# A change to a kernel

A Trainium2 kernel in Tile for eight cores. Each change is traced through the code before it is run; then its result is given, and at the end why.

## The inputs

From the reference program:

~~~python
kernel_name = 'mk_perceiver_d1_seqx_r4_191c13'
~~~

The reference program's inputs, by name, type and shape, before any split over the cores:

~~~text
x: bfloat16 [128, 32, 1024]
ctx_1024: bfloat16 [128, 257, 256]
mask_SxS2_ff0: bfloat16 [32, 257]
L0_attn_Lambda_ri: bfloat16 [64, 2]
L0_attn_p_ri: bfloat16 [64, 2]
L0_attn_q_ri: bfloat16 [64, 2]
L0_attn_Vc_ri: bfloat16 [64, 64, 2]
L0_attn_Ct_ri: bfloat16 [1, 64, 2]
L0_attn_Bp: bfloat16 [64, 1]
L0_attn_D: bfloat16 [1]
L0_attn_log_step: bfloat16 [1]
L0_ffn_A_w: bfloat16 [512, 1024]
L0_ffn_B_w: bfloat16 [1024, 512]
L0_ffn_Wq_w: bfloat16 [16, 1024]
L0_ffn_keys: bfloat16 [64, 16]
~~~

## The kernel

This version passes the check below.

~~~python
import numpy as np
import ml_dtypes
import concourse.bass as bass
import concourse.tile as tile
from concourse import mybir
A = mybir.AluOpType
F = mybir.ActivationFunctionType
AX = mybir.AxisListType
f32 = mybir.dt.float32
bf16 = mybir.dt.bfloat16
PSUM = bass.MemoryType.PSUM
NB = 16
NT = 4
EPS = 1e-5
def input_shard_spec():
    c = ("core_a", "core_b", "hbm")
    return {"x": (c, None, None), "ctx_1024": (c, None, None)}
def _consts():
    p = np.arange(128)
    ident = np.eye(128)
    onehot = (np.arange(256)[None, :] % 32 == p[:, None] % 32).astype(float)
    col = np.arange(32)
    indk = np.zeros((128, 4, 2, 32))
    for bi in range(4):
        for h in range(2):
            indk[:, bi, h, :] = col[None, :] == (bi * 8 + h * 4 + p[:, None] // 32)
    cb = np.concatenate([ident, onehot, indk.reshape(128, 256), np.kron(np.eye(4), np.eye(32)[::-1])], axis=1)
    k = np.arange(1024)
    phi = np.pi * k / 1024
    cos2 = np.cos(phi).reshape(2, 512)
    sin2 = np.sin(phi).reshape(2, 512)
    cosn = np.repeat(cos2, 64, axis=0)
    sinn = np.repeat(sin2, 64, axis=0)
    kk = 128 * np.arange(8)[None, :] + p[:, None]
    cosc = np.cos(np.pi * kk / 1024)
    ph = 2 * np.pi * kk[:, None, :] * (np.arange(8)[None, :, None] + 0.5) / 1024
    er, ei = np.cos(ph), np.sin(ph)
    e = np.zeros((128, 2, 8, 2, 8))
    e[:, 0, :, 0, :] = er
    e[:, 0, :, 1, :] = -ei
    e[:, 1, :, 0, :] = ei
    e[:, 1, :, 1, :] = er
    ang = 2 * np.pi * np.outer(p, p) / 128
    dc = np.cos(ang) / 1024
    ds = -np.sin(ang) / 1024
    eye2 = np.zeros((128, 128))
    eye2[:64, :64] = np.eye(64)
    eye2[:64, 64:] = np.eye(64)
    cf = np.concatenate([cosn, sinn, cosc, e.reshape(128, 256), dc, ds, eye2], axis=1)
    return cb.astype(ml_dtypes.bfloat16), cf.astype(np.float32)
def kernel(tc, ins, outs):
    nc = tc.nc
    V, S, T, G = nc.vector, nc.scalar, nc.tensor, nc.gpsimd
    x, ctx, mask = ins["x"], ins["ctx_1024"], ins["mask_SxS2_ff0"]
    out = outs[0]
    cb_np, cf_np = _consts()
    cb_d = nc.inline_tensor(cb_np, name="const_b")
    cf_d = nc.inline_tensor(cf_np, name="const_f")
    from contextlib import ExitStack
    with ExitStack() as es:
        sb1 = es.enter_context(tc.tile_pool(name="sb1", bufs=1))
        sb2 = es.enter_context(tc.tile_pool(name="sb2", bufs=2))
        sb3 = es.enter_context(tc.tile_pool(name="sb3", bufs=3))
        psc = es.enter_context(tc.tile_pool(name="psc", bufs=1, space=PSUM))
        pmm = es.enter_context(tc.tile_pool(name="pmm", bufs=2, space=PSUM))
        pff = es.enter_context(tc.tile_pool(name="pff", bufs=2, space=PSUM))
        p1 = es.enter_context(tc.tile_pool(name="p1", bufs=1, space=PSUM))
        dr = es.enter_context(tc.tile_pool(name="dr", bufs=1, space=bass.MemoryType.DRAM))
        every = sb1.tile([128, 8, NT, 1024], bf16, name="every")
        xf = x[:, :, :].flatten_outer_dims()
        xt = [sb1.tile([128, 1024], bf16, name=f"x{t}") for t in range(NT)]
        cn = []
        def load_ctx(t, parts):
            c = sb1.tile([128, 4, 2, 256], bf16, name=f"ctx{t}", tag="cx", bufs=3)
            cn.append(c)
            n = 4 // parts
            for i in range(parts):
                nc.sync.dma_start(
                    out=c[:, i * n:(i + 1) * n].rearrange("p b c f -> p b (c f)"),
                    in_=ctx[t * 4 + i * n:t * 4 + (i + 1) * n, 0:256, :].rearrange("b (p c) f -> p b (c f)", c=2))
        prm_b = sb1.tile([64, 6], bf16, name="prm_b")
        lam_b = sb1.tile([64, 2], bf16, name="lam_b")
        vc_b = sb1.tile([64, 64, 2], bf16, name="vc_b")
        bp_b = sb1.tile([64, 64], bf16, name="bp_b")
        ls_b = sb1.tile([64, 1], bf16, name="ls_b")
        d_b = sb1.tile([1, 1], bf16, name="d_b")
        cb = sb1.tile([128, 768], bf16, name="cb")
        cf = sb1.tile([128, 1672], f32, name="cf")
        warm = sb1.tile([1, 1], f32, name="warm")
        V.memset(warm[:], 0.0)
        S.activation(warm[:], warm[:], F.Exp)
        nhalf = sb1.tile([128, 1], f32, name="nhalf")
        V.memset(nhalf[:], -0.5)
        nc.sync.dma_start(out=xt[0][:], in_=xf[0:128, :])
        nc.scalar.dma_start(out=cb[:], in_=cb_d[:, :])
        nc.scalar.dma_start(out=vc_b[:], in_=ins["L0_attn_Vc_ri"][:, :, :])
        load_ctx(0, 4)
        nc.scalar.dma_start(out=bp_b[:], in_=ins["L0_attn_Bp"][:, :].rearrange("n o -> o n").broadcast_to([64, 64]))
        nc.scalar.dma_start(out=prm_b[:, 0:2], in_=ins["L0_attn_Ct_ri"][0, :, :])
        nc.scalar.dma_start(out=prm_b[:, 2:4], in_=ins["L0_attn_q_ri"][:, :])
        nc.scalar.dma_start(out=prm_b[:, 4:6], in_=ins["L0_attn_p_ri"][:, :])
        nc.sync.dma_start(out=lam_b[:], in_=ins["L0_attn_Lambda_ri"][:, :])
        nc.sync.dma_start(out=ls_b[:], in_=ins["L0_attn_log_step"][:].unsqueeze(0).broadcast_to([64, 1]))
        nc.sync.dma_start(out=d_b[:], in_=ins["L0_attn_D"][:].unsqueeze(0))
        ident = cb[:, 0:128]
        onehot = cb[:, 128:384]
        flip = cb[:, 640:768]
        indk = cb[:, 384:640].rearrange("p (b h c) -> p b h c", b=4, h=2)
        mrep = sb1.tile([128, 257], bf16, name="mrep")
        nc.sync.dma_start(out=mrep[:], in_=mask[:, :].unsqueeze(0).broadcast_to([4, 32, 257]))
        ctl = sb1.tile([NB, 256], bf16, name="ctl")
        nc.sync.dma_start(out=ctl[:], in_=ctx[:, 256, :])
        v256 = sb1.tile([32, NT, 33], bf16, name="v256")
        V.memset(v256[:], 1.0)
        for t in range(NT):
            nc.sync.dma_start(
                out=v256[:, t, 0:32],
                in_=ctx[t * 4:t * 4 + 4, 256, :].rearrange("b (g d) -> b g d", d=32))
        nc.sync.dma_start(out=cf[:], in_=cf_d[:, :])
        a_n = sb1.tile([128, 4, 1024], bf16, name="a_n")
        b_n = sb1.tile([128, 8, 512], bf16, name="b_n")
        wq = sb1.tile([16, 1024], bf16, name="wq")
        ky = sb1.tile([64, 16], bf16, name="ky")
        nc.sync.dma_start(out=xt[1][:], in_=xf[128:256, :])
        load_ctx(1, 1)
        nc.sync.dma_start(out=a_n[:], in_=ins["L0_ffn_A_w"][:, :].rearrange("(j p) m -> p j m", p=128))
        nc.sync.dma_start(out=wq[:], in_=ins["L0_ffn_Wq_w"][:, :])
        nc.sync.dma_start(out=ky[:], in_=ins["L0_ffn_keys"][:, :])
        nc.sync.dma_start(out=b_n[:], in_=ins["L0_ffn_B_w"][:, :].rearrange("(j p) m -> p j m", p=128))
        for t in range(2, NT):
            nc.sync.dma_start(out=xt[t][:], in_=xf[t * 128:(t + 1) * 128, :])
            load_ctx(t, 1)
        v33 = [sb1.tile([128, 4, 2, 8, 33], bf16, name=f"v33_{t}") for t in range(2)]
        for t in range(2):
            V.memset(v33[t][:, :, :, :, 32:33], 1.0)
        ones = sb1.tile([128, 1], bf16, name="ones")
        V.memset(ones[:], 1.0)
        mz = sb1.tile([128, 32], bf16, name="mz")
        V.memset(mz[:], 0.0)
        mrows = [sb1.tile([128, 128], bf16, name=f"mrow{i}") for i in range(2)]
        for m in mrows:
            V.memset(m[:], 0.0)
        crow = sb1.tile([128, 1024], bf16, name="crow")
        V.memset(crow[:], 0.0)
        V.tensor_copy(mz[0:32, :], mrep[0:32, 256:257].broadcast_to([32, 32]))
        ptl = p1.tile([128, 2, NB], bf16, name="ptl", tag="tr")
        for h in range(2):
            T.transpose(ptl[:, h], ctl[:, h * 128:(h + 1) * 128], ident[0:NB, 0:NB])
        k256 = sb1.tile([128, 2, NB], bf16, name="k256")
        V.tensor_copy(k256[:], ptl[:])
        kd = sb1.tile([128, NT, 4, 2, 32], bf16, name="kd")
        vd = sb1.tile([32, 2, 4, 8, 33], bf16, name="vd")
        def tails(t):
            for h in range(2):
                G.tensor_tensor(
                    kd[:, t, :, h, :], indk[:, :, h, :],
                    k256[:, h, t * 4:t * 4 + 4].unsqueeze(2).broadcast_to([128, 4, 32]), A.mult)
            G.tensor_tensor(
                vd[:, t % 2].rearrange("p b g e -> p (b g) e"),
                ident[0:32, 0:32].unsqueeze(2).broadcast_to([32, 32, 33]),
                v256[:, t, :].unsqueeze(1).broadcast_to([32, 32, 33]), A.mult)
        def rstd_of(mv, name, scale=1.0):
            ve = sb3.tile([128, 2], f32, name=name, tag="rstd")
            if scale == 1.0:
                V.tensor_scalar(ve[:, 0:1], mv[:, 1:2], EPS, None, A.add)
            else:
                V.tensor_scalar(ve[:, 0:1], mv[:, 1:2], EPS, scale, A.add, A.mult)
            G.tensor_tensor(ve[:, 1:2], ve[:, 0:1], nhalf[:], A.pow)
            return ve[:, 1:2]
        def stats(src, name):
            st = sb3.tile([128, 2, 6], f32, name=name + "s", tag="bst")
            for i in range(2):
                V.bn_stats(st[:, i], src[:, i * 512:(i + 1) * 512])
            mv = sb3.tile([128, 2], f32, name=name + "m", tag="bmv")
            V.bn_aggr(mv[:], st[:])
            return mv
        xp, qT, et, kT, ex, an, x1T = {}, {}, {}, {}, {}, {}, {}
        qs = {}
        def q_stats(t):
            mv = stats(xt[t], f"q{t}")
            rs = rstd_of(mv, f"qr{t}", 32.0)
            xp[t] = sb2.tile([128, 2, 4, 4, 32], bf16, name="xp")
            for h in range(2):
                G.tensor_copy(xp[t][:, h], xt[t][:, h * 512:(h + 1) * 512].rearrange("p (g r d) -> p r g d", g=4, r=4))
            qs[t] = (mv, rs)
        def q_norm(t):
            mv, rs = qs[t]
            qn = sb2.tile([128, 1024], bf16, name="qn", bufs=1)
            V.tensor_scalar(qn[:], xp[t][:].rearrange("p h r g d -> p (h r g d)"), mv[:, 0:1], rs, A.subtract, A.mult)
            qs[t] = qn
        def q_trans(t):
            pq = p1.tile([128, 2, 4, 128], bf16, name="pq", tag="tr")
            qv = qs[t][:].rearrange("p (h r k) -> p h r k", h=2, r=4)
            for h in range(2):
                for r in range(4):
                    T.transpose(pq[:, h, r], qv[:, h, r], ident)
            qT[t] = sb2.tile([128, 2, 4, 128], bf16, name="qT")
            S.copy(qT[t][:], pq[:])
        def q_tail(t):
            pe = p1.tile([32, 128], f32, name="pe", tag="tr")
            T.matmul(pe[:], lhsT=mz[:], rhs=onehot[:, 0:128], start=True, stop=False)
            for bi in range(4):
                for h in range(2):
                    T.matmul(pe[:].rearrange("p (r s) -> p r s", r=4), lhsT=kd[:, t, bi, h, :],
                             rhs=qT[t][:, h, :, bi * 32:bi * 32 + 32], start=False, stop=(bi == 3 and h == 1))
            et[t] = sb2.tile([32, 128], bf16, name="et")
            S.activation(et[t][:], pe[:], F.Exp)
        def keys(i):
            t, bi = divmod(i, 4)
            pk = p1.tile([128, 2, 256], bf16, name="pk", tag="tr")
            for h in range(2):
                for c in range(2):
                    T.transpose(pk[:, h, c * 128:(c + 1) * 128], cn[t][:, bi, c, h * 128:(h + 1) * 128], ident)
            kT[i] = sb2.tile([128, 2, 256], bf16, name="kT")
            V.tensor_copy(kT[i][:], pk[:])
            G.tensor_copy(v33[t % 2][:, bi, :, :, 0:32], cn[t][:, bi].rearrange("p c (g d) -> p c g d", d=32))
        def scores(i, gp):
            t, bi = divmod(i, 4)
            ps = psc.tile([128, 2, 2, 2, 128], f32, name="ps")
            for c in range(2):
                for g2 in range(2):
                    lo = 32 * (2 * gp + g2)
                    T.matmul(ps[:, g2, :, c, :], lhsT=mrep[lo:lo + 32, c:256:2],
                             rhs=onehot[lo:lo + 32, :].rearrange("p (h k) -> p h k", h=2),
                             start=(c == 0), stop=False, skip_group_check=True)
            for c in range(2):
                for h in range(2):
                    for g2 in range(2):
                        lo = 32 * (2 * gp + g2)
                        T.matmul(ps[:, g2, h, c, :].rearrange("p (r s) -> p r s", r=4),
                                 lhsT=kT[i][lo:lo + 32, h, c * 128:(c + 1) * 128],
                                 rhs=qT[t][lo:lo + 32, h, :, bi * 32:bi * 32 + 32],
                                 start=False, stop=(c == 1 and h == 1), skip_group_check=True)
            e = sb3.tile([128, 2, 2, 2, 128], bf16, name="e", bufs=3)
            S.activation(e[:], ps[:], F.Exp)
            ex[i, gp] = e
        def values(i):
            t, bi = divmod(i, 4)
            pv = p1.tile([128, 8, 33], f32, name="pv", tag="pv")
            T.matmul(pv[:], lhsT=et[t][:], rhs=vd[:, t % 2, bi], start=True, stop=False, skip_group_check=True)
            for gp in range(2):
                for g2 in range(2):
                    for h in range(2):
                        g = h * 4 + gp * 2 + g2
                        for c in range(2):
                            T.matmul(pv[:, g, :], lhsT=ex[i, gp][:, g2, h, c, :], rhs=v33[t % 2][:, bi, c, g, :],
                                     start=False, stop=(gp == 1 and g2 == 1 and h == 1 and c == 1),
                                     skip_group_check=True)
            rc = sb3.tile([128, 8], f32, name="rc")
            V.reciprocal(rc[:], pv[:, :, 32])
            an[i] = sb1.tile([128, 8, 32], bf16, name=f"an{bi}", tag=f"an{bi}", bufs=2)
            V.tensor_tensor(an[i][:], pv[:, :, 0:32], rc[:].unsqueeze(2).broadcast_to([128, 8, 32]), A.mult)
        toep = sb1.tile([128, 1024], bf16, name="toep")
        def s4_gen():
            cosn, sinn = cf[:, 0:512], cf[:, 512:1024]
            cosc = cf[:, 1024:1032]
            ec = cf[:, 1032:1288].rearrange("p (o i) -> p o i", o=16)
            dc, ds = cf[:, 1288:1416], cf[:, 1416:1544]
            eye2 = cf[0:64, 1544:1672]
            w = sb1.tile([64, 128], f32, name="s4w")
            G.tensor_tensor(w[:].rearrange("p (c j) -> p c j", c=2),
                            vc_b[:].rearrange("p j c -> p c j"),
                            bp_b[:].unsqueeze(1).broadcast_to([64, 2, 64]), A.mult)
            X = sb1.tile([64, 2, 2], f32, name="s4X")
            Y = sb1.tile([64, 2, 2], f32, name="s4Y")
            V.tensor_reduce(Y[:, 0, :], w[:].rearrange("p (c j) -> p c j", c=2), AX.X, A.add)
            G.tensor_copy(X[:], prm_b[:, 0:4].rearrange("p (a c) -> p a c", a=2))
            G.tensor_copy(Y[:, 1, :], prm_b[:, 4:6])
            prm = sb1.tile([64, 20], f32, name="prm")
            t1 = sb1.tile([64, 2, 2, 2], f32, name="s4t1")
            t2 = sb1.tile([64, 2, 2, 2], f32, name="s4t2")
            for i, tt in ((0, t1), (1, t2)):
                G.tensor_tensor(tt[:].rearrange("p a b c -> p a (b c)"),
                                X[:, :, i:i + 1].broadcast_to([64, 2, 4]),
                                Y[:].rearrange("p b c -> p (b c)").unsqueeze(1).broadcast_to([64, 2, 4]), A.mult)
            vm = prm[:, 0:16].rearrange("p (m a b c) -> p m a b c", m=2, a=2, b=2)
            G.tensor_tensor(vm[:, 0, :, :, 0], t1[:, :, :, 0], t2[:, :, :, 1], A.add)
            G.tensor_tensor(vm[:, 0, :, :, 1], t1[:, :, :, 1], t2[:, :, :, 0], A.subtract)
            G.tensor_copy(vm[:, 1, :, :, 0], vm[:, 0, :, :, 1])
            G.tensor_scalar(vm[:, 1, :, :, 1], vm[:, 0, :, :, 0], -1.0, None, A.mult)
            G.tensor_scalar(prm[:, 16:17], lam_b[:, 0:1], -1.0, None, A.mult)
            G.tensor_copy(prm[:, 17:18], lam_b[:, 1:2])
            ex = sb1.tile([64, 1], f32, name="s4ex")
            S.activation(ex[:], ls_b[:], F.Exp, scale=-1.0)
            G.tensor_scalar(prm[:, 18:19], ex[:], 2.0, None, A.mult)
            yield
            pp = pmm.tile([128, 19], f32, name="pp", tag="mm")
            T.matmul(pp[:], lhsT=eye2, rhs=prm[:, 0:19], start=True, stop=True)
            pm = sb1.tile([128, 19], f32, name="pm")
            V.tensor_copy(pm[:], pp[:])
            a = sb1.tile([128, 512], f32, name="s4a")
            b = sb1.tile([128, 512], f32, name="s4b")
            c = sb1.tile([128, 512], f32, name="s4c")
            d = sb1.tile([128, 512], f32, name="s4d")
            V.tensor_scalar(a[:], cosn, pm[:, 16:17], None, A.mult)
            V.tensor_scalar(c[:], cosn, pm[:, 17:18], None, A.mult)
            V.scalar_tensor_tensor(b[:], sinn, pm[:, 18:19], c[:], A.mult, A.subtract)
            G.tensor_tensor(c[:], a[:], a[:], A.mult)
            V.tensor_tensor(d[:], b[:], b[:], A.mult)
            V.tensor_tensor(d[:], d[:], c[:], A.add)
            V.reciprocal(c[:], d[:])
            G.tensor_tensor(a[:], a[:], c[:], A.mult)
            V.tensor_tensor(b[:], b[:], c[:], A.mult)
            yield
            ts = sb1.tile([128, 8, 8], f32, name="s4ts")
            for h in range(2):
                pt = pmm.tile([128, 4, 8], f32, name="pt", tag="mm")
                lo = 64 * h
                for cc in range(4):
                    T.matmul(pt[:, cc, :], lhsT=a[lo:lo + 64, cc * 128:(cc + 1) * 128], rhs=pm[lo:lo + 64, 0:8],
                             start=(cc == 0), stop=False, skip_group_check=True)
                    T.matmul(pt[:, cc, :], lhsT=b[lo:lo + 64, cc * 128:(cc + 1) * 128], rhs=pm[lo:lo + 64, 8:16],
                             start=False, stop=(cc == 3), skip_group_check=True)
                V.tensor_copy(ts[:, h * 4:h * 4 + 4, :], pt[:])
            z = sb1.tile([128, 12, 8], f32, name="s4z")
            def tx(i, c):
                return ts[:, :, 2 * i + c]
            def m(o, p, q, op=A.mult):
                G.tensor_tensor(z[:, o], p, q, op)
            m(0, tx(3, 0), cosc)
            G.tensor_scalar(z[:, 0], z[:, 0], 1.0, None, A.add)
            m(1, tx(3, 1), cosc)
            m(2, z[:, 0], z[:, 0])
            m(3, z[:, 1], z[:, 1])
            m(2, z[:, 2], z[:, 3], A.add)
            V.reciprocal(z[:, 4], z[:, 2])
            m(4, z[:, 4], cosc)
            m(5, tx(1, 0), tx(2, 0))
            m(6, tx(1, 1), tx(2, 1))
            m(5, z[:, 5], z[:, 6], A.subtract)
            m(7, tx(1, 0), tx(2, 1))
            m(8, tx(1, 1), tx(2, 0))
            m(7, z[:, 7], z[:, 8], A.add)
            m(8, z[:, 5], z[:, 0])
            m(9, z[:, 7], z[:, 1])
            m(8, z[:, 8], z[:, 9], A.add)
            m(9, z[:, 7], z[:, 0])
            m(10, z[:, 5], z[:, 1])
            m(9, z[:, 9], z[:, 10], A.subtract)
            m(8, z[:, 8], z[:, 4])
            m(9, z[:, 9], z[:, 4])
            ar = sb1.tile([128, 2, 8], f32, name="s4ar")
            G.tensor_tensor(ar[:, 0], tx(0, 0), z[:, 8], A.subtract)
            G.tensor_tensor(ar[:, 1], tx(0, 1), z[:, 9], A.subtract)
            pb = sb1.tile([128, 16, 16], f32, name="s4pb")
            G.tensor_tensor(pb[:], ec, ar[:].rearrange("p a b -> p (a b)").unsqueeze(1).broadcast_to([128, 16, 16]),
                            A.mult)
            bs = sb1.tile([128, 16], f32, name="s4bs")
            V.tensor_reduce(bs[:], pb[:], AX.X, A.add)
            yield
            pkk = pmm.tile([128, 8], f32, name="pkk", tag="mm")
            T.matmul(pkk[:], lhsT=dc, rhs=bs[:, 0:8], start=True, stop=False)
            T.matmul(pkk[:], lhsT=ds, rhs=bs[:, 8:16], start=False, stop=True)
            ks = sb1.tile([128, 8], f32, name="ks")
            V.tensor_copy(ks[:], pkk[:])
            V.tensor_tensor(ks[0:1, 0:1], ks[0:1, 0:1], d_b[:], A.add)
            kb = sb1.tile([128, 8], bf16, name="kb")
            V.tensor_copy(kb[:], ks[:])
            kpad = dr.tile([1, 1536], bf16, name="kpad")
            zr = sb1.tile([1, 512], bf16, name="zr")
            G.memset(zr[:], 0.0)
            nc.sync.dma_start(out=kpad[:, 0:512], in_=zr[:])
            nc.sync.dma_start(out=kpad[0, 512:1536].rearrange("(p e) -> p e", e=8), in_=kb[:])
            base = kpad[:]
            hank = sb1.tile([128, 1024], bf16, name="hank", tag="s4d")
            for g in range(4):
                src = bass.AP(base.tensor, base.offset + 512 - 31 - 128 * g, [[1, 32], [1, 1024]])
                nc.sync.dma_start(out=hank[32 * g:32 * g + 32, :], in_=src)
            yield
            for h in range(2):
                ph = pmm.tile([128, 512], f32, name="ph", tag="mm")
                T.matmul(ph[:], lhsT=flip, rhs=hank[:, h * 512:(h + 1) * 512], start=True, stop=True)
                V.tensor_copy(toep[:, h * 512:(h + 1) * 512], ph[:])
            yield
            for h in range(2):
                pc = p1.tile([1, 512], f32, name="pc", tag="tr")
                conv(pc, lambda hh, r: ones[:], h)
                V.tensor_copy(crow[0:1, h * 512:(h + 1) * 512], pc[:])
        def conv(po, lhs, h, last=True, part=None):
            n = 0 if part != 1 else 1
            for hh in range(h + 1) if part is None else (part,):
                for r in range(4):
                    off = 512 * (h - hh) - 32 * r
                    if off >= 0:
                        o, w = po[:, :], toep[:, off:off + 512]
                    else:
                        o, w = po[:, -off:512], toep[:, 0:512 + off]
                    T.matmul(o, lhsT=lhs(hh, r), rhs=w, start=(n == 0), stop=(last and hh == h and r == 3),
                             skip_group_check=True)
                    n += 1
        aT = sb1.tile([128, 8, 512], bf16, name="aT")
        bT = sb1.tile([128, 4, 1024], bf16, name="bT")
        wT = sb1.tile([128, 8, 64], bf16, name="wT")
        def weights_gen():
            ac = a_n
            am = sb1.tile([128, 8], f32, name="am")
            for j in range(4):
                S.activation(aT[:, 2 * j:2 * j + 2, :].rearrange("p a b -> p (a b)"), a_n[:, j], F.Copy, scale=-1.0 / 1024, accum_out=am[:, j:j + 1])
            yield
            for j in range(4):
                V.tensor_scalar(ac[:, j], a_n[:, j], am[:, j:j + 1], None, A.add)
            yield
            for m2 in range(4):
                pw = pff.tile([128, 2, 4, 128], bf16, name="pw", tag="ff")
                for i in range(2):
                    for j in range(4):
                        T.transpose(pw[:, i, j], ac[:, j, (m2 * 2 + i) * 128:(m2 * 2 + i + 1) * 128], ident)
                S.copy(aT[:, m2 * 2:m2 * 2 + 2, :], pw[:].rearrange("p i j n -> p i (j n)"))
                yield
            for n in range(4):
                pw = pff.tile([128, 8, 128], bf16, name="pw2", tag="ff")
                for j in range(8):
                    T.transpose(pw[:, j], b_n[:, j, n * 128:(n + 1) * 128], ident)
                S.mul(bT[:, n, :], pw[:].rearrange("p j n -> p (j n)"), 2.0)
                yield
            pk = pff.tile([16, 64], bf16, name="pkey", tag="ff")
            T.transpose(pk[:], ky[:], ident[0:64, 0:64])
            kyT = sb1.tile([16, 64], bf16, name="kyT")
            V.tensor_copy(kyT[:], pk[:])
            wc = wq
            S.activation(wT[0:16].rearrange("p m e -> p (m e)"), wq[:, 0:512], F.Copy, scale=-1.0 / 1024, accum_out=am[0:16, 5:6])
            S.activation(wT[0:16].rearrange("p m e -> p (m e)"), wq[:, 512:1024], F.Copy, scale=-1.0 / 1024, accum_out=am[0:16, 6:7])
            V.tensor_tensor(am[0:16, 4:5], am[0:16, 5:6], am[0:16, 6:7], A.add)
            V.tensor_scalar(wc[:], wq[:], am[0:16, 4:5], None, A.add)
            pw = pff.tile([128, 8, 64], f32, name="pwt", tag="ff")
            for m in range(8):
                T.matmul(pw[:, m], lhsT=wc[:, m * 128:(m + 1) * 128], rhs=kyT[:], start=(m == 0), stop=(m == 7),
                         skip_group_check=True)
            V.tensor_copy(wT[:], pw[:])
        x2s, nxts = {}, {}
        def rest1(t):
            x1 = sb2.tile([128, 2, 4, 128], bf16, name="x1T")
            xv = xp[t][:].rearrange("p h r g d -> p h r (g d)")
            for h in range(2):
                px = pmm.tile([128, 4, 128], f32, name="px", tag="mm")
                for r in range(4):
                    T.matmul(px[:, r, :], lhsT=xv[:, h, r], rhs=ident, start=(r == 0), stop=False,
                             skip_group_check=True)
                for bi in range(4):
                    T.matmul(px[:, :, bi * 32:bi * 32 + 32],
                             lhsT=an[4 * t + bi][:, h * 4:h * 4 + 4, :],
                             rhs=ident.rearrange("p (r s) -> p r s", r=4), start=False, stop=(bi == 3),
                             skip_group_check=True)
                S.copy(x1[:, h], px[:])
            yield
            mrow = mrows[t % 2]
            x1s = sb2.tile([128, 1024], bf16, name="x1s", bufs=1)
            for h in range(2):
                pi = pmm.tile([128, 512], f32, name="pi", tag="mm")
                pv_ = pi[:].rearrange("p (g r d) -> p r g d", g=4, r=4)
                for r in range(4):
                    T.matmul(pv_[:, r], lhsT=x1[:, h, r, :], rhs=ident.rearrange("p (g d) -> p g d", g=4),
                             start=(r == 0), stop=(r == 3), skip_group_check=True)
                S.copy(x1s[:, h * 512:(h + 1) * 512], pi[:])
            yield
            mv = stats(x1s, f"c{t}")
            mb = sb2.tile([128, 1], bf16, name="mb")
            V.tensor_scalar(mb[:], mv[:, 0:1], -1.0, None, A.mult)
            rs = rstd_of(mv, f"cr{t}")
            po = []
            for h in range(2):
                p = pmm.tile([128, 512], f32, name="po", tag="mm")
                if h == 1:
                    conv(p, lambda hh, r: x1[:, hh, r, :], h, last=False, part=0)
                    yield
                    conv(p, lambda hh, r: x1[:, hh, r, :], h, last=False, part=1)
                    mean_row(t, mb)
                else:
                    conv(p, lambda hh, r: x1[:, hh, r, :], h, last=False)
                po.append(p)
                yield
            x2 = x2s[t] = sb2.tile([128, 1024], bf16, name="x2", bufs=3)
            for h in range(2):
                T.matmul(po[h][:], lhsT=mrow[:], rhs=crow[:, h * 512:(h + 1) * 512], start=False, stop=True,
                         skip_group_check=True)
                V.scalar_tensor_tensor(x2[:, h * 512:(h + 1) * 512], po[h][:], rs, x1s[:, h * 512:(h + 1) * 512],
                                       A.mult, A.add)
        def mean_row(t, mb):
            pm_ = p1.tile([1, 128], f32, name="pmean", tag="tr")
            T.matmul(pm_[:], lhsT=mb[:], rhs=ident, start=True, stop=True)
            V.tensor_copy(mrows[t % 2][0:1, :], pm_[:])
        def rest2(t):
            x2 = x2s[t]
            u2T = sb2.tile([128, 8, 128], bf16, name="u2T", bufs=1)
            pu = pff.tile([128, 8, 128], bf16, name="pu", tag="ff")
            for m in range(8):
                T.transpose(pu[:, m], x2[:, m * 128:(m + 1) * 128], ident)
            S.copy(u2T[:], pu[:])
            mv2 = stats(x2, f"f{t}")
            rs2 = rstd_of(mv2, f"fr{t}")
            yield
            psr = pff.tile([128, 64], f32, name="psr", tag="ff")
            for m in range(8):
                T.matmul(psr[:], lhsT=u2T[:, m], rhs=wT[:, m], start=(m == 0), stop=(m == 7))
            s0 = sb2.tile([128, 64], f32, name="s0")
            V.tensor_copy(s0[:], psr[:])
            pz = pff.tile([128, 512], f32, name="pz", tag="ff")
            for m in range(4):
                T.matmul(pz[:], lhsT=u2T[:, m], rhs=aT[:, m], start=(m == 0), stop=False)
            yield
            for m in range(4, 8):
                T.matmul(pz[:], lhsT=u2T[:, m], rhs=aT[:, m], start=False, stop=(m == 7))
            r8 = sb2.tile([128, 16], f32, name="r8")
            s1 = sb2.tile([128, 64], f32, name="s1")
            s2 = sb2.tile([128, 64], f32, name="s2")
            nm = sb2.tile([128, 4], f32, name="nm")
            V.max(r8[:, 0:8], s0[:])
            V.scalar_tensor_tensor(nm[:, 0:1], r8[:, 0:1], -1.0, rs2, A.mult, A.mult)
            eg = sb2.tile([128, 64], f32, name="eg")
            S.activation(eg[:], s0[:], F.Exp, bias=nm[:, 0:1], scale=rs2)
            V.match_replace(s1[:], r8[:, 0:8], s0[:], -3e38)
            V.max(r8[:, 8:16], s1[:])
            V.match_replace(s2[:], r8[:, 8:16], s1[:], -3e38)
            gt = sb2.tile([128, 64], f32, name="gt")
            V.scalar_tensor_tensor(gt[:], s2[:], -3e38, eg[:], A.is_le, A.mult, accum_out=nm[:, 1:2])
            V.reciprocal(nm[:, 2:3], nm[:, 1:2])
            V.tensor_tensor(nm[:, 3:4], nm[:, 2:3], rs2, A.mult)
            zg = sb2.tile([128, 64, 8], bf16, name="zg")
            V.scalar_tensor_tensor(zg[:], pz[:].rearrange("p (e k) -> p e k", k=8), nm[:, 3:4],
                                   gt[:].unsqueeze(2).broadcast_to([128, 64, 8]), A.mult, A.mult)
            yield
            zf = zg[:].rearrange("p e k -> p (e k)")
            pzt = pff.tile([128, 4, 128], bf16, name="pzt", tag="ff")
            for n in range(4):
                T.transpose(pzt[:, n], zf[:, n * 128:(n + 1) * 128], ident)
            zT = sb2.tile([128, 4, 128], bf16, name="zT")
            V.tensor_copy(zT[:], pzt[:])
            yield
            o = sb2.tile([128, 1024], bf16, name="o")
            for h in range(2):
                pf = pff.tile([128, 512], f32, name="pf", tag="ff")
                for n in range(4):
                    T.matmul(pf[:], lhsT=zT[:, n], rhs=bT[:, n, h * 512:(h + 1) * 512], start=(n == 0), stop=(n == 3))
                V.tensor_tensor(o[:, h * 512:(h + 1) * 512], pf[:], x2[:, h * 512:(h + 1) * 512], A.add)
                if t == NT - 1:
                    send(t, o, h, NT - 1 + h)
                    store()
                yield
            if t < NT - 1:
                send(t, o, slice(0, 2), t)
        of = out[:, :, :].flatten_outer_dims().rearrange("(r t p) (h f) -> t p r h f", r=8, p=128, h=2)
        late = []
        every_ = every[:].rearrange("p r t (h f) -> p r t h f", h=2)
        with tc.collective(replica_groups=[list(range(8))], shared_outs=[every[:]], sems=NT + 1) as cc, \
                tc.manual_schedule():
            def send(t, o, h, k):
                if isinstance(h, slice):
                    dst, src, pat = every[:, :, t, :], o[:], of[t].rearrange("p r h f -> p r (h f)")
                else:
                    dst, src, pat = every[:, :, t, h * 512:(h + 1) * 512], o[:, h * 512:(h + 1) * 512], of[t][:, :, h]
                inc = cc.remote_dma_broadcast_einops(dst, src, remote_sem=cc.sems[k], repeat="R p f -> S p R f")
                cc.wait_inc(cc.sems[k], inc, acquire=[dst])
                late.append((pat, dst))
            def store():
                while late:
                    pat, dst = late.pop(0)
                    nc.sync.dma_start(out=pat, in_=dst)
            def nxt(it):
                return next(it, None)
            q_stats(0)
            q_norm(0)
            s4 = s4_gen()
            wts = weights_gen()
            q_trans(0)
            keys(0)
            tails(0)
            nxt(s4)
            r1 = r2 = iter(())
            for i in range(24):
                t, bi = divmod(i, 4)
                if bi == 0:
                    for _ in r1:
                        pass
                    if t >= 2:
                        r2 = rest2(t - 2)
                if i + 1 < 16:
                    if bi == 3:
                        q_trans(t + 1)
                    keys(i + 1)
                if i == 0:
                    q_tail(0)
                if i < 16:
                    scores(i, 0)
                if i in (1, 2, 3, 4, 5):
                    nxt(s4)
                nxt(r1)
                if bi == 0:
                    nxt(r2)
                if 1 <= i <= 16:
                    values(i - 1)
                if bi == 0:
                    if 1 <= t <= 4:
                        r1 = rest1(t - 1)
                else:
                    nxt(r2)
                if i < 16:
                    scores(i, 1)
                if bi:
                    nxt(r1)
                else:
                    nxt(r2)
                if i < 8:
                    nxt(wts)
                    nxt(wts)
                if bi == 1 and t + 1 < NT:
                    q_stats(t + 1)
                    tails(t + 1)
                if bi == 2 and t + 1 < NT:
                    q_norm(t + 1)
                if bi == 3 and t + 1 < NT:
                    q_tail(t + 1)
                if bi == 3:
                    for _ in r2:
                        pass
                if bi == 2:
                    store()
~~~

## The check

Each version is built for the chip and then run in the instruction-level simulator with its race detector on. The run must end, and the outputs must be finite and agree with the reference within bounds. A version can fail by a data race, a semaphore race, a deadlock, NaN or inf, wrong values, a read of memory that it has not written, or a refusal by the build. The simulator fills memory that was never written with NaN and refuses most reads of bytes that still belong to an earlier tile. Tile gives a tile its slot at its first write; tiles of one tag take their slots in the order in which the code first writes them, while other ready work may be reordered; a deadlock over slots is found when the kernel is built.

## Change 1, to the kernel above

~~~diff
--- before.py
+++ after.py
@@ -3,6 +3,8 @@
 import concourse.bass as bass
 import concourse.tile as tile
 from concourse import mybir
+from concourse.kernels.custom_comms.operand import DstId, get_peer_info, remote_transfer
+from concourse.libnrt import PhysicalAddress
 A = mybir.AluOpType
 F = mybir.ActivationFunctionType
 AX = mybir.AxisListType
@@ -87,12 +89,15 @@
         cb = sb1.tile([128, 768], bf16, name="cb")
         cf = sb1.tile([128, 1672], f32, name="cf")
         warm = sb1.tile([1, 1], f32, name="warm")
-        V.memset(warm[:], 0.0)
-        S.activation(warm[:], warm[:], F.Exp)
-        nhalf = sb1.tile([128, 1], f32, name="nhalf")
-        V.memset(nhalf[:], -0.5)
+        epst = sb1.tile([128, 2], f32, name="epst")
+        V.memset(warm[:], 1.0)
+        V.memset(epst[:, 0:1], EPS)
+        V.memset(epst[:, 1:2], 32 * EPS)
+        S.activation(warm[:], warm[:], F.Ln)
         nc.sync.dma_start(out=xt[0][:], in_=xf[0:128, :])
         nc.scalar.dma_start(out=cb[:], in_=cb_d[:, :])
+        mrep = sb1.tile([128, 257], bf16, name="mrep")
+        nc.scalar.dma_start(out=mrep[:], in_=mask[:, :].unsqueeze(0).broadcast_to([4, 32, 257]))
         nc.scalar.dma_start(out=vc_b[:], in_=ins["L0_attn_Vc_ri"][:, :, :])
         load_ctx(0, 4)
         nc.scalar.dma_start(out=bp_b[:], in_=ins["L0_attn_Bp"][:, :].rearrange("n o -> o n").broadcast_to([64, 64]))
@@ -106,8 +111,6 @@
         onehot = cb[:, 128:384]
         flip = cb[:, 640:768]
         indk = cb[:, 384:640].rearrange("p (b h c) -> p b h c", b=4, h=2)
-        mrep = sb1.tile([128, 257], bf16, name="mrep")
-        nc.sync.dma_start(out=mrep[:], in_=mask[:, :].unsqueeze(0).broadcast_to([4, 32, 257]))
         ctl = sb1.tile([NB, 256], bf16, name="ctl")
         nc.sync.dma_start(out=ctl[:], in_=ctx[:, 256, :])
         v256 = sb1.tile([32, NT, 33], bf16, name="v256")
@@ -142,30 +145,29 @@
             V.memset(m[:], 0.0)
         crow = sb1.tile([128, 1024], bf16, name="crow")
         V.memset(crow[:], 0.0)
-        V.tensor_copy(mz[0:32, :], mrep[0:32, 256:257].broadcast_to([32, 32]))
-        ptl = p1.tile([128, 2, NB], bf16, name="ptl", tag="tr")
-        for h in range(2):
-            T.transpose(ptl[:, h], ctl[:, h * 128:(h + 1) * 128], ident[0:NB, 0:NB])
         k256 = sb1.tile([128, 2, NB], bf16, name="k256")
-        V.tensor_copy(k256[:], ptl[:])
+        def tail_keys():
+            V.tensor_copy(mz[0:32, :], mrep[0:32, 256:257].broadcast_to([32, 32]))
+            ptl = p1.tile([128, 2, NB], bf16, name="ptl", tag="tr")
+            for h in range(2):
+                T.transpose(ptl[:, h], ctl[:, h * 128:(h + 1) * 128], ident[0:NB, 0:NB])
+            V.tensor_copy(k256[:], ptl[:])
         kd = sb1.tile([128, NT, 4, 2, 32], bf16, name="kd")
         vd = sb1.tile([32, 2, 4, 8, 33], bf16, name="vd")
-        def tails(t):
+        def tails_k(t):
             for h in range(2):
                 G.tensor_tensor(
                     kd[:, t, :, h, :], indk[:, :, h, :],
                     k256[:, h, t * 4:t * 4 + 4].unsqueeze(2).broadcast_to([128, 4, 32]), A.mult)
+        def tails_v(t):
             G.tensor_tensor(
                 vd[:, t % 2].rearrange("p b g e -> p (b g) e"),
                 ident[0:32, 0:32].unsqueeze(2).broadcast_to([32, 32, 33]),
                 v256[:, t, :].unsqueeze(1).broadcast_to([32, 32, 33]), A.mult)
         def rstd_of(mv, name, scale=1.0):
             ve = sb3.tile([128, 2], f32, name=name, tag="rstd")
-            if scale == 1.0:
-                V.tensor_scalar(ve[:, 0:1], mv[:, 1:2], EPS, None, A.add)
-            else:
-                V.tensor_scalar(ve[:, 0:1], mv[:, 1:2], EPS, scale, A.add, A.mult)
-            G.tensor_tensor(ve[:, 1:2], ve[:, 0:1], nhalf[:], A.pow)
+            S.activation(ve[:, 0:1], mv[:, 1:2], F.Ln, bias=epst[:, 1:2] if scale != 1.0 else epst[:, 0:1], scale=scale)
+            S.activation(ve[:, 1:2], ve[:, 0:1], F.Exp, scale=-0.5)
             return ve[:, 1:2]
         def stats(src, name):
             st = sb3.tile([128, 2, 6], f32, name=name + "s", tag="bst")
@@ -181,7 +183,7 @@
             rs = rstd_of(mv, f"qr{t}", 32.0)
             xp[t] = sb2.tile([128, 2, 4, 4, 32], bf16, name="xp")
             for h in range(2):
-                G.tensor_copy(xp[t][:, h], xt[t][:, h * 512:(h + 1) * 512].rearrange("p (g r d) -> p r g d", g=4, r=4))
+                (V if t == 0 else G).tensor_copy(xp[t][:, h], xt[t][:, h * 512:(h + 1) * 512].rearrange("p (g r d) -> p r g d", g=4, r=4))
             qs[t] = (mv, rs)
         def q_norm(t):
             mv, rs = qs[t]
@@ -189,7 +191,7 @@
             V.tensor_scalar(qn[:], xp[t][:].rearrange("p h r g d -> p (h r g d)"), mv[:, 0:1], rs, A.subtract, A.mult)
             qs[t] = qn
         def q_trans(t):
-            pq = p1.tile([128, 2, 4, 128], bf16, name="pq", tag="tr")
+            pq = pff.tile([128, 2, 4, 128], bf16, name="pq", tag="ff")
             qv = qs[t][:].rearrange("p (h r k) -> p h r k", h=2, r=4)
             for h in range(2):
                 for r in range(4):
@@ -197,7 +199,7 @@
             qT[t] = sb2.tile([128, 2, 4, 128], bf16, name="qT")
             S.copy(qT[t][:], pq[:])
         def q_tail(t):
-            pe = p1.tile([32, 128], f32, name="pe", tag="tr")
+            pe = pff.tile([32, 128], f32, name="pe", tag="ff")
             T.matmul(pe[:], lhsT=mz[:], rhs=onehot[:, 0:128], start=True, stop=False)
             for bi in range(4):
                 for h in range(2):
@@ -212,7 +214,9 @@
                 for c in range(2):
                     T.transpose(pk[:, h, c * 128:(c + 1) * 128], cn[t][:, bi, c, h * 128:(h + 1) * 128], ident)
             kT[i] = sb2.tile([128, 2, 256], bf16, name="kT")
-            V.tensor_copy(kT[i][:], pk[:])
+            (S.copy if i < 5 else V.tensor_copy)(kT[i][:], pk[:])
+        def vals(i):
+            t, bi = divmod(i, 4)
             G.tensor_copy(v33[t % 2][:, bi, :, :, 0:32], cn[t][:, bi].rearrange("p c (g d) -> p c g d", d=32))
         def scores(i, gp):
             t, bi = divmod(i, 4)
@@ -540,31 +544,53 @@
                 send(t, o, slice(0, 2), t)
         of = out[:, :, :].flatten_outer_dims().rearrange("(r t p) (h f) -> t p r h f", r=8, p=128, h=2)
         late = []
-        every_ = every[:].rearrange("p r t (h f) -> p r t h f", h=2)
+        phys = {}
+        for k in range(128):
+            pa = PhysicalAddress.from_phys(k)
+            phys[pa.to_logical()] = pa
         with tc.collective(replica_groups=[list(range(8))], shared_outs=[every[:]], sems=NT + 1) as cc, \
                 tc.manual_schedule():
             def send(t, o, h, k):
-                if isinstance(h, slice):
-                    dst, src, pat = every[:, :, t, :], o[:], of[t].rearrange("p r h f -> p r (h f)")
-                else:
-                    dst, src, pat = every[:, :, t, h * 512:(h + 1) * 512], o[:, h * 512:(h + 1) * 512], of[t][:, :, h]
-                inc = cc.remote_dma_broadcast_einops(dst, src, remote_sem=cc.sems[k], repeat="R p f -> S p R f")
-                cc.wait_inc(cc.sems[k], inc, acquire=[dst])
-                late.append((pat, dst))
+                cols = slice(0, 1024) if isinstance(h, slice) else slice(h * 512, (h + 1) * 512)
+                pat = of[t].rearrange("p r h f -> p r (h f)")[:, :, cols]
+                if k == 0:
+                    cc.wait_entry_barrier(synchronizes=[every[:]])
+                for arm in tc.SwitchCoreId([mybir.EngineType.Pool], n=128):
+                    rank = arm.logical % 8
+                    base = arm.logical - rank
+                    if rank:
+                        peer = get_peer_info(arm.pa, phys[base])
+                        cc.remote_dma_fused([remote_transfer(
+                            dst_ids=[DstId(rid=phys[base].rid, pnc=phys[base].pnc)],
+                            dma_engine_mask=peer.peer_dma_mask, remote_sem=cc.sems[k].sem,
+                            src=o[:, cols], dst=every[:, rank, t, cols])])
+                late.append((k, pat, o[:, cols], every[:, :, t, cols]))
             def store():
                 while late:
-                    pat, dst = late.pop(0)
-                    nc.sync.dma_start(out=pat, in_=dst)
+                    k, pat, own, got = late.pop(0)
+                    for arm in tc.SwitchCoreId([mybir.EngineType.Pool, mybir.EngineType.SP], n=128):
+                        if arm.logical % 8 == 0:
+                            inc = sum(get_peer_info(phys[arm.logical + q], arm.pa).peer_dma_mask.bit_count()
+                                      for q in range(1, 8))
+                            cc.wait_inc(cc.sems[k], inc, acquire=[got])
+                            nc.sync.dma_start(out=pat[:, 0], in_=own)
+                            nc.sync.dma_start(out=pat[:, 1:8], in_=got[:, 1:8])
             def nxt(it):
                 return next(it, None)
+            s4 = s4_gen()
+            wts = weights_gen()
             q_stats(0)
             q_norm(0)
-            s4 = s4_gen()
-            wts = weights_gen()
+            keys(0)
             q_trans(0)
-            keys(0)
-            tails(0)
             nxt(s4)
+            vals(0)
+            tail_keys()
+            tails_k(0)
+            keys(1)
+            vals(1)
+            nxt(s4)
+            tails_v(0)
             r1 = r2 = iter(())
             for i in range(24):
                 t, bi = divmod(i, 4)
@@ -573,15 +599,16 @@
                         pass
                     if t >= 2:
                         r2 = rest2(t - 2)
-                if i + 1 < 16:
+                if 1 < i + 1 < 16:
                     if bi == 3:
                         q_trans(t + 1)
                     keys(i + 1)
+                    vals(i + 1)
+                if i < 16:
+                    scores(i, 0)
                 if i == 0:
                     q_tail(0)
-                if i < 16:
-                    scores(i, 0)
-                if i in (1, 2, 3, 4, 5):
+                if i in (2, 3, 4):
                     nxt(s4)
                 nxt(r1)
                 if bi == 0:
@@ -595,17 +622,20 @@
                     nxt(r2)
                 if i < 16:
                     scores(i, 1)
+                if i == 5:
+                    nxt(s4)
                 if bi:
                     nxt(r1)
                 else:
                     nxt(r2)
-                if i < 8:
+                if 1 < i < 8:
                     nxt(wts)
                     nxt(wts)
                 if bi == 1 and t + 1 < NT:
                     q_stats(t + 1)
-                    tails(t + 1)
+                    tails_k(t + 1)
                 if bi == 2 and t + 1 < NT:
+                    tails_v(t + 1)
                     q_norm(t + 1)
                 if bi == 3 and t + 1 < NT:
                     q_tail(t + 1)
~~~

### Trace

1. Hunks in order.
 - Imports of `DstId, get_peer_info, remote_transfer, PhysicalAddress`.
 - `nhalf` goes; `epst` [128,2] f32 arrives; `warm` now takes `F.Ln` of 1.0.
 - The `mrep` load moves from the sync to the scalar queue.
 - The `mz` copy, `ptl` and `k256` move into `tail_keys()`; `tails` splits into `tails_k` and `tails_v`.
 - `rstd_of` becomes two ScalarE activations.
 - `xp[0]` is copied on VectorE.
 - `pq` and `pe` move from tag "tr" (p1, one slot) to tag "ff" (pff, two slots).
 - The `kT` copy goes to ScalarE for i<5; `vals` splits from `keys`.
 - `every_` goes, `phys` arrives; `send` and `store` now gather to rank 0.
 - The prologue and the s4/wts steps are rescheduled.

2. Removed names: are `nhalf`, `every_` or `tails(` still read? `nhalf` was read only by the old pow line, `every_` by nothing, and both `tails` calls were replaced. `epst` has both columns written by memsets before any `rstd_of`. No dangling name.

3. `rstd_of` numerics. Old with scale 32: ((var+EPS)*32)^-0.5. New: Ln(32*var + 32*EPS), then Exp(-0.5*that), which is the same value. With scale 1.0 the bias is `epst[:, 0:1]` = EPS. The operands are f32 [128,1] in SBUF, and ScalarE takes a per-partition bias. The Trainium skill puts exp and ln in one shared table set and gives exp an error budget of 400 ULP, small beside the bf16 results. The in-place `warm` Ln of 1 is 0. The values hold.

4. The `rstd` tag has three slots. Order of first writes: qr2 at i=5, cr0 at i=6, fr0 at i=8, qr3 at i=9, cr1 at i=10. cr1 needs cr0 released; cr0's last reader is the `x2` statement of rest1(0), drained at the top of i=8. The allocation order matches the old one.

5. PSUM: psc holds 8*128 f32 = 4 KiB, two banks; pmm two, pff two, p1 "tr" and "pv" two. Total eight. `pq` is 2*4*128 bf16 = 2 KiB, one bank; `pe` is 512 B. Both fit an "ff" slot.

6. Can `pq` or `pe` starve on "ff" while `pz` stays open across a yield? At i=8, the first r2 step runs `pu`, the second runs `psr` and half of `pz`. At i=9, the next step finishes `pz` and its reader `zg`. `q_trans` and `q_tail` come only at bi==3 (i=3, 7, 11). At i=11 `q_trans(3)` precedes the `pf` step, after `pzt` was copied at i=10. `q_tail(3)` follows the evacuated first `pf`; the r2 drain then writes the second `pf`. For i=16 and i=20 nothing else uses "ff". In i=2..7 every `pw` is copied out within its step. So no tile waits for a slot whose reader is queued later.

7. Step counts. s4 has five yields, so six resumptions are needed: two in the prologue, i=2,3,4, and one at i=5. That is six. `toep` is complete at i=4; `crow` is written at i=5 before the second `nxt(r1)`; `conv` starts at i=6. wts has ten yields, so eleven resumptions: two each for i=2..7 give twelve. The eleventh is at i=7, which writes `wT` before rest2(0) at i=8. The old sixteen were surplus.

8. Prologue. `keys(0)` fills `kT[0]`, `q_trans(0)` fills `qT[0]`, `tail_keys` writes `mz` and `k256`, then `tails_k(0)` writes `kd[0]`. `q_tail(0)` comes after `scores(0,0)`, yet before `values(0)` at i=1, which is the first reader of `et[0]`. `keys(1)` and `vals(1)` run early, and `1 < i + 1` skips them at i=0. The two `kT` slots hold 0 and 1; `keys(2)` at i=1 reuses slot 0 after both scores of 0.

9. `tails_v(t+1)` at bi==2 writes `vd[(t+1)%2]`. Its previous readers are the values of t-1, the last being values(4t-1) at i=4t, already issued. The next reader is values(4t+4) at i=4t+5. `vals(i+1)` precedes values(i+1). These accesses are tracked by tile.

10. Queues: the second s4 step in the prologue makes VectorE wait for `cf`. That load sits on sync before `load_ctx(3)`, the only load that has to wait for a `cx` slot. `load_ctx(3)` waits for `keys(3)` and `vals(3)` at i=2; neither needs the `kpad` DMAs behind it on sync (i=3). No cycle. ScalarE's `kT` copy and `rstd` wait only on earlier-issued work.

11. `send`. Before the first (k=0) `wait_entry_barrier(synchronizes=[every[:]])` runs outside the switch, so every core takes part. Rank r then writes `every[:, r, t, cols]` on its base core, r=1..7: disjoint destinations. Full rows use k=0..2, halves use k=3 and 4; `sems=NT + 1` is 5.

12. `store` on rank 0 waits for the sum of the mask bit counts over q=1..7. The sender uses `get_peer_info(arm.pa, phys[base])`, the waiter `get_peer_info(phys[arm.logical + q], arm.pa)`: same pair and direction. One semaphore serves each k once, so no second transfer can fill the count. The Trainium skill says each participating DMA engine posts a strongly ordered +1 after its data, which fits one increment per mask bit; how the fused call counts is not printed. `acquire=[got]` orders the output DMA after the wait.

13. Rank 0 does not write `every[:, 0]`; is it read? The store takes `own` for `pat[:, 0]` and `got[:, 1:8]` for the rest. Shapes for a full tile: `pat[:, 0]` [128,1024], `got[:, 1:8]` [128,7,1024]. Unwritten row 0 is never read.

14. `o` has two slots. o(0): sent at i=11, stored at i=14, slot rewritten at i=19. o(1): sent at i=15, stored at i=18, rewritten at i=23. The store's read is issued before reuse each time. On the other ranks reuse depends on the remote DMA's local completion, whose tracking is inside the unprinted call. At i=23 each half is sent and stored in turn; rank 0's stall cannot block a peer's send.

15. Seven of every eight cores now never write `out`. Whether the check reads their copy is not shown. If it does, the NaN fill shows up. The arm test `arm.logical % 8 == 0` gathers a complete result onto one core per group, which is coherent if that core's output is compared.

16. Weighing: no certain fault appears in the local schedule, slots, banks or numerics. The riskiest new access is `got[:, 1:8]`, closed by `cc.wait_inc(cc.sems[k], inc, acquire=[got])`. Remaining doubts are the unwritten `out` on non-base cores (NaN), then the fused call's increment count. The forecast is a pass with moderate confidence.

Verdict before the run: it passes the check (chance of passing: 66 in 100).

### Result

The version passed the check.

## Why change 1 passed

A near version read memory that it had not written, or went out of bounds:

~~~text
concourse.bass_interp.WorkerFailure: Worker process crashed during simulation: 2 (exit code 1), 3 (exit code 1), 4 (exit code 1), 5 (exit code 1), 6 (exit code 1), 7 (exit code 1)
Worker 2 raised RuntimeError: Attempt to read data for sbuf tensor every_117 (id: 6) accessed memory that's uninitialized
(The other workers' errors are in this exception's `raised`, and on stderr.)
~~~

From that version to this one:

~~~diff
--- before.py
+++ after.py
@@ -565,13 +565,15 @@
                             dma_engine_mask=peer.peer_dma_mask, remote_sem=cc.sems[k].sem,
                             src=o[:, cols], dst=every[:, rank, t, cols])])
-                    else:
-                        inc = sum(get_peer_info(phys[base + q], arm.pa).peer_dma_mask.bit_count() for q in range(1, 8))
-                        cc.wait_inc(cc.sems[k], inc, acquire=[every[:, :, t, cols]])
-                late.append((pat[:, 0], o[:, cols]))
-                late.append((pat[:, 1:8], every[:, 1:8, t, cols]))
+                late.append((k, pat, o[:, cols], every[:, :, t, cols]))
             def store():
                 while late:
-                    pat, src = late.pop(0)
-                    nc.sync.dma_start(out=pat, in_=src)
+                    k, pat, own, got = late.pop(0)
+                    for arm in tc.SwitchCoreId([mybir.EngineType.Pool, mybir.EngineType.SP], n=128):
+                        if arm.logical % 8 == 0:
+                            inc = sum(get_peer_info(phys[arm.logical + q], arm.pa).peer_dma_mask.bit_count()
+                                      for q in range(1, 8))
+                            cc.wait_inc(cc.sems[k], inc, acquire=[got])
+                            nc.sync.dma_start(out=pat[:, 0], in_=own)
+                            nc.sync.dma_start(out=pat[:, 1:8], in_=got[:, 1:8])
             def nxt(it):
                 return next(it, None)
~~~

Only the base core of each eight receives anything. `send` addresses `phys[base]`, so on ranks 1 to 7 nothing ever fills `every`. The break was easiest in `store`, which runs on all cores. The line that keeps it right is `if arm.logical % 8 == 0:`, which encloses both the `cc.wait_inc` and the two output DMAs. On the base core, `pat[:, 0]` comes from `own`, because row 0 is not sent either, and `got[:, 1:8]` is covered by `acquire=[got]`.

The near version declared the wait in an arm of `send` but queued `every[:, 1:8, t, cols]` for an unconditional `nc.sync.dma_start` in `store`. `wait_inc` executes nothing here and holds back dependents of `acquire`. A dependent after the join waits for the largest total, and the join pads the other arms up to it, so ranks without a delivery also went on to read. The message says so: worker 2 reads `every_117` "that's uninitialized", and workers 2 to 7 crashed. Why the others are not listed, the message does not show.

The deciding rule is the checker's, as the message shows it here: a DMA may not read SBUF memory that was never written. Which core has written it follows from the code.

On a chip. No chip run of this version is shown, and a pass in the simulator leaves that open.

The trace in hindsight. The forecast was right. Steps 11, 13 and 15 hold the real grounds: pushes go only to the base core, row 0 is taken from `own`, and `arm.logical % 8 == 0` guards the read. Step 16 gave the credit to the `cc.wait_inc` line instead, though the arm guard is what the near version lacked.

Step 4 is false in "drained at the top of i=8". `rest1(0)` has five yields, so six resumptions, two each at i=5, 6 and 7: the `x2` statement runs at i=7. Step 6's "only at bi==3" leaves out `q_trans(0)` in the prologue and `q_tail(0)` at i=0, and step 7's "`conv` starts at i=6" leaves out the call at i=5 that makes `crow`; neither slip touches the result. Step 12's "`store` on rank 0 waits" is false: `wait_inc` only declares, and the DMA reading `got` waits.

The pass settles the doubts in steps 12 and 15 about the increment count and `out` on the other cores. Steps 12 and 14 rested partly on the unprinted fused call.

To carry over. When an all-to-all broadcast becomes a gather to one core, check that every later read of the receive buffer sits in the arm of the core that receives, since a wait declared in one arm does not keep the other cores from reading unwritten bytes.
